# A change to a kernel

A Trainium2 kernel in Tile for eight cores. Each change is traced through the code before it is run; then its result is given, and at the end why.

## The inputs

From the reference program:

~~~python
kernel_name = 'mk_adaln_d1_jaxref_r8_39fba8'
~~~

The reference program's inputs, by name, type and shape, before any split over the cores:

~~~text
L0_attn_x: bfloat16 [1, 2048, 128]
L0_attn_W_attn: bfloat16 [128, 384]
L0_attn_b_attn: bfloat16 [384]
L0_attn_W_proj: bfloat16 [128, 128]
L0_attn_b_proj: bfloat16 [128]
L0_ffn_router_w: bfloat16 [8, 128]
L0_ffn_w1: bfloat16 [8, 512, 128]
L0_ffn_w2: bfloat16 [8, 128, 512]
L0_ffn_expert_scale: bfloat16 [8]
L0_c: bfloat16 [1, 128]
L0_wmod: bfloat16 [128, 768]
~~~

## The kernel

This version passes the check below. Lines that stand in the diff are not repeated here, as marked.

~~~python
import numpy as np
import ml_dtypes
import concourse.bass as bass
import concourse.tile as tile
from concourse import mybir
BF = mybir.dt.bfloat16
F16 = mybir.dt.float16
F32 = mybir.dt.float32
I32 = mybir.dt.int32
U32 = mybir.dt.uint32
ALU = mybir.AluOpType
ACT = mybir.ActivationFunctionType
ENG = mybir.EngineType
T = 2048
NT = 256
NB = 16
H = 16
E = 8
FT = 4
EPS = 1e-5
BIG = 30000.0
def input_shard_spec():
    return {}
def _bf(a):
    return np.ascontiguousarray(a).astype(ml_dtypes.bfloat16)
def _tables():
    p = np.arange(128)
    s = np.arange(128)
    mask = np.zeros((8, 128, 128), np.float16)
    for i in range(8):
        for jl in range(16):
            mask[i, (p % 64) == jl, :] = np.where(s > 8 * jl + i, -BIG, 0.0)
    tq = np.ones((8, 3, NT), np.float16)
    for i in range(8):
        tq[i, 1, :] = -(8 * np.arange(NT) + i)
    cst = np.zeros((128, 128 + 64), np.float16)
    cst[:, 0:128] = np.eye(128)
    for jl in range(16):
        for m in range(4):
            cst[(p % 64) == jl, 128 + 16 * m + jl] = 1.0
    sk = np.ones((2, T), np.float16)
    sk[0] = np.arange(T)
    aux = np.zeros((2, 2, 2, 128), np.float32)
    for rp in range(2):
        for half in range(2):
            r = 2 * rp + half
            aux[0, 0, rp, 64 * half + 32] = 2.0 ** (-4 * r)
            aux[0, 1, rp, 64 * half + 33] = 2.0 ** (-4 * r)
            aux[1, 0, rp, 64 * half + 32] = 1.0
            aux[1, 1, rp, 64 * half + 33] = 1.0
    f32 = np.zeros((128, 12), np.float32)
    for m in range(4):
        q = p % 64
        f32[(q < 32) & (q // 8 == m), m] = 8 ** -0.5
        f32[(q == 32) | (q == 33), m] = 2.0 ** (-(m + 1))
    f32[:, 4:12] = np.arange(8)
    return mask, tq, cst, sk, _bf(aux), f32
def bank_tasks(a, b):
    segs = []
    for kb in range(NB):
        ja = max(a, 16 * kb)
# ... lines 62 to 82 stand in the diff
    x = ins["L0_attn_x"]
    out = outs[0]
    tmask, ttq, tcst, tsk, taux, tf32 = _tables()
    dMask = nc.inline_tensor(tmask, name="tabMask")
    dTq = nc.inline_tensor(ttq, name="tabTq")
    dCst = nc.inline_tensor(tcst, name="tabCst")
    dSk = nc.inline_tensor(tsk, name="tabSk")
    dAux = nc.inline_tensor(taux, name="tabAux")
    dF32 = nc.inline_tensor(tf32, name="tabF32")
    pid = nc.sync.partition_id()
    TILES = [(0, 128), (128, 192), (192, 256)]
    with (
        tc.sbuf_pool(name="w", bufs=1) as W,
        tc.sbuf_pool(name="pp", bufs=3) as PP,
# ... lines 97 to 103 stand in the diff
        def psm(shape, dt, name):
            return PM.tile(shape, dt, tag="m", name=name)
        xf = x[0]
# ... lines 107 to 127 stand in the diff
        nc.gpsimd.dma_start(out=auxl[34:35, 1].rearrange("o r (h c) -> o r h c", h=2)[:, :, :, 0:32],
# ... lines 129 to 150 stand in the diff
        nc.gpsimd.dma_start(out=rw[:], in_=ins["L0_ffn_router_w"][:, :])
        esb = W.tile([128, E], BF, name="esb")
        nc.gpsimd.dma_start(out=esb[:], in_=ins["L0_ffn_expert_scale"].rearrange("(o c) -> o c", o=1).broadcast_to([128, E]))
        w1T = W.tile([128, E, 512], BF, name="w1T")
        w2T = W.tile([128, FT, E, 128], BF, name="w2T")
# ... lines 156 to 267 stand in the diff
        xrB = W.tile([64, 2, 128], F32, name="xrB")
        w2g = W.tile([128, FT, E, 128], BF, name="w2g")
        rwT = W.tile([128, 8], F32, name="rwT")
        id32 = W.tile([128, 128], F32, name="id32")
        def prep_steps():
            scb = W.tile([128, 128], BF, name="scb")
            nc.vector.tensor_copy(scb[:], sc[:].to_broadcast([128, 128]))
            nc.gpsimd.tensor_copy(id32[:], id16)
            idb = W.tile([8, 8], BF, name="idb")
# ... lines 277 to 283 stand in the diff
            gs = W.tile([128, 2, 128], F32, name="gs")
            nc.vector.tensor_copy(gs[:], gp[:])
            g1 = W.tile([128, 2, 128], F32, name="g1")
            nc.gpsimd.tensor_scalar(g1[:], gs[:], 0.0, 2.0, ALU.is_ge, ALU.mult)
            nc.gpsimd.tensor_scalar(g1[:], g1[:], -1.0, None, ALU.add)
            g2 = W.tile([128, 2, 128], F32, name="g2")
            nc.gpsimd.tensor_tensor(g2[:], gs[:], g1[:], ALU.mult)
# ... lines 291 to 297 stand in the diff
            bpp = psm([128, 128], F32, "bpp")
            nc.tensor.matmul(bpp[:], bvb[:], Wp[:], start=True, stop=True)
            bt = W.tile([128, 128], F32, name="bt")
            nc.vector.tensor_tensor(bt[:], bpp[:], bpb[:], ALU.add)
            nc.gpsimd.tensor_tensor(bt[:], bt[:], gg[:, 0, :], ALU.mult)
            nc.gpsimd.tensor_tensor(xrA[:], xo[:, 0, :], bt[:], ALU.add)
# ... lines 304 to 310 stand in the diff
        mineB = W.tile([64, 2, 128], BF, name="mineB")
        def qk(hs):
            task, rp = hs["task"], hs["rp"]
            S = PS.tile([128, 2, 512], F32, tag="s", name="S")
            hs["S"] = S
            off = 0
            for si, (kb, ja, nn) in enumerate(task["segs"]):
                jd = ja - 16 * kb
                for half in range(2):
                    pr = slice(64 * half, 64 * half + 64)
                    nc.tensor.matmul(S[:, half, off:off + 4 * nn], KT[pr, rp, 128 * kb:128 * kb + 128], Qt[pr, rp, :, ja:ja + nn],
                                     start=(si == 0), stop=(jd >= 16), skip_group_check=True)
                if jd < 16:
                    w = 16 - jd
                    for half in range(2):
                        pr = slice(64 * half, 64 * half + 64)
                        nc.tensor.matmul(S[:, half, off:off + 4 * nn].rearrange("p (m j) -> p m j", m=4)[:, :, 0:w], mskt[pr, :], oneh[pr, :, jd:16],
                                         start=False, stop=True, skip_group_check=True)
                off += 4 * nn
            task["tot"] = off
        def ex(hs):
            task, rp = hs["task"], hs["rp"]
            if rp == 0:
                task["P"] = PP.tile([128, 4, 512], BF, tag="p", name="P")
            n = task["tot"]
            nc.scalar.activation(task["P"][:, 2 * rp:2 * rp + 2, 0:n], hs["S"][:, :, 0:n], ACT.Exp)
        def av(task):
            off = 0
            O, a = task["O"], task["a"]
            for (kb, ja, nn) in task["segs"]:
                for m in range(4):
                    for r in range(4):
                        nc.tensor.matmul(O[32 * r:32 * r + 9, m, ja - a:ja - a + nn], Vt[:, kb, 4 * r + m, :], task["P"][:, r, off + m * nn:off + m * nn + nn],
                                         start=(task["first"] and kb == task["segs"][0][0] and m == 0),
                                         stop=(task["last"] and kb == task["segs"][-1][0] and m == 3), skip_group_check=True)
                off += 4 * nn
# ... lines 347 to 435 stand in the diff
                for q in range(ge):
                    e = ge * g + q
                    if e == E - 1:
                        na = mine
# ... lines 440 to 537 stand in the diff
            ib = cc.remote_dma_broadcast_einops(everyB[:], mineB[:], remote_sem=rb, repeat="R p t f -> S p R t f")
            cc.wait_inc(ra, ia, acquire=[everyA[:]])
            cc.wait_inc(rb, ib, acquire=[everyB[:]])
        nc.sync.dma_start(out=out[0, 0:1024, :].rearrange("(p i) c -> p i c", i=8), in_=everyA[:])
        for u in range(2):
            (nc.scalar if u else nc.sync).dma_start(out=out[0, 1024 + 512 * u:1536 + 512 * u, :].rearrange("(p i) c -> p i c", i=8), in_=everyB[:, :, u, :])
~~~

## The check

Each version is built for the chip and then run in the instruction-level simulator with its race detector on. The run must end, and the outputs must be finite and agree with the reference within bounds. A version can fail by a data race, a semaphore race, a deadlock, NaN or inf, wrong values, a read of memory that it has not written, or a refusal by the build. The simulator fills memory that was never written with NaN and refuses most reads of bytes that still belong to an earlier tile. Tile gives a tile its slot at its first write; tiles of one tag take their slots in the order in which the code first writes them, while other ready work may be reordered; a deadlock over slots is found when the kernel is built.

## Change 1, to the kernel above

~~~diff
--- before.py
+++ after.py
@@ -62,21 +62,11 @@
         if ja < b:
             segs.append((kb, ja, b - ja))
     out = []
-    i, k = 0, len(segs) - 1
-    while i <= k:
-        cap = 128
-        cur = [segs[i]]
-        used = segs[i][2]
-        i += 1
-        while i <= k and used + segs[i][2] <= cap:
-            cur.append(segs[i])
-            used += segs[i][2]
-            i += 1
-        while k >= i and used + segs[k][2] <= cap:
-            cur.append(segs[k])
-            used += segs[k][2]
-            k -= 1
-        out.append(cur)
+    for sg in segs:
+        if out and sum(u[2] for u in out[-1]) + sg[2] <= 128:
+            out[-1].append(sg)
+        else:
+            out.append([sg])
     return out
 def kernel(tc, ins, outs):
     nc = tc.nc
@@ -97,7 +87,7 @@
         tc.sbuf_pool(name="wk", bufs=2) as WK,
         tc.psum_pool(name="ps", bufs=2) as PS,
         tc.psum_pool(name="po", bufs=1) as PO,
-        tc.psum_pool(name="pm", bufs=2) as PM,
+        tc.psum_pool(name="pm", bufs=3) as PM,
         nc.allow_non_contiguous_dma(reason="small"),
         nc.allow_low_precision(reason="fp16"),
     ):
@@ -107,21 +97,37 @@
         xn = W.tile([128, NB, 128], BF, name="xn")
         def load_x(eng, c):
             eng.dma_start(out=xn[:, 4 * c:4 * c + 4, :], in_=xf[512 * c:512 * c + 512, :].rearrange("(b p) c -> p b c", p=128))
+        eps0 = W.tile([128, 1], F32, name="eps0")
+        nc.vector.memset(eps0[:], 0.0)
+        eps1 = W.tile([128, 1], F32, name="eps1")
+        nc.scalar.activation(eps1[:], eps0[:], ACT.Exp)
         xo = W.tile([128, 2, 128], BF, name="xo")
         xview = xf.rearrange("(t p i) c -> i p t c", t=2, p=128, i=8)
+        load_x(nc.scalar, 0)
+        nc.sync.dma_start(out=xo[:], in_=xview[bass.ds(pid, 1)].rearrange("o p t c -> (o p) t c"))
         cT = W.tile([128, 1], BF, name="cT")
         nc.scalar.dma_start(out=cT[:], in_=ins["L0_c"].rearrange("o c -> c o"))
-        load_x(nc.sync, 0)
         wm = W.tile([128, 768], BF, name="wm")
         nc.scalar.dma_start(out=wm[:], in_=ins["L0_wmod"][:, :])
-        nc.sync.dma_start(out=xo[:], in_=xview[bass.ds(pid, 1)].rearrange("o p t c -> (o p) t c"))
         Wa = W.tile([128, 384], BF, name="Wa")
         nc.scalar.dma_start(out=Wa[:], in_=ins["L0_attn_W_attn"][:, :])
-        load_x(nc.sync, 1)
         cst = W.tile([128, 192], F16, name="cst")
         nc.gpsimd.dma_start(out=cst[:], in_=dCst[:, :])
         id16 = cst[:, 0:128]
         oneh = cst[:, 128:192].rearrange("p (m j) -> p m j", m=4)
+        tqt = W.tile([35, NT], F16, name="tqt")
+        nc.sync.dma_start(out=tqt[32:35, :], in_=dTq[bass.ds(pid, 1)].rearrange("o r j -> (o r) j"))
+        cf = W.tile([128, 12], F32, name="cf")
+        nc.scalar.dma_start(out=cf[:], in_=dF32[:, :])
+        hm = cf[:, 0:4]
+        io8 = cf[:, 4:12]
+        load_x(nc.sync, 1)
+        mskt = W.tile([128, 128], F16, name="mskt")
+        nc.sync.dma_start(out=mskt[:], in_=dMask[bass.ds(pid, 1)].rearrange("o p s -> (o p) s"))
+        load_x(nc.sync, 2)
+        load_x(nc.sync, 3)
+        xo2 = W.tile([64, 2, 128], BF, name="xo2")
+        nc.sync.dma_start(out=xo2[:], in_=xf.rearrange("(t u p i) c -> i t p u c", t=2, u=2, p=64, i=8)[bass.ds(pid, 1), 1].rearrange("o p u c -> (o p) u c"))
         auxl = W.tile([35, 2, 2, 128], BF, name="auxl")
         nc.gpsimd.memset(auxl[:], 0.0)
         nc.gpsimd.dma_start(out=auxl[32:34], in_=dAux[:, :, :, :].rearrange("q k r m -> k q r m"))
@@ -129,22 +135,16 @@
                             in_=ins["L0_attn_b_attn"][0:128].rearrange("(o r h c) -> o r h c", o=1, r=2, h=2))
         skt = W.tile([34, T], F16, name="skt")
         nc.gpsimd.dma_start(out=skt[32:34, :], in_=dSk[:, :])
-        tqt = W.tile([35, NT], F16, name="tqt")
-        nc.sync.dma_start(out=tqt[32:35, :], in_=dTq[bass.ds(pid, 1)].rearrange("o r j -> (o r) j"))
-        mskt = W.tile([128, 128], F16, name="mskt")
-        nc.sync.dma_start(out=mskt[:], in_=dMask[bass.ds(pid, 1)].rearrange("o p s -> (o p) s"))
-        cf = W.tile([128, 12], F32, name="cf")
-        nc.scalar.dma_start(out=cf[:], in_=dF32[:, :])
-        hm = cf[:, 0:4]
-        io8 = cf[:, 4:12]
-        load_x(nc.sync, 2)
-        load_x(nc.sync, 3)
-        xo2 = W.tile([64, 2, 128], BF, name="xo2")
-        nc.sync.dma_start(out=xo2[:], in_=xf.rearrange("(t u p i) c -> i t p u c", t=2, u=2, p=64, i=8)[bass.ds(pid, 1), 1].rearrange("o p u c -> (o p) u c"))
+        Wqk = W.tile([128, 2, 2, 2, 64], BF, name="Wqk")
+        nc.gpsimd.memset(Wqk[:], 0.0)
+        for q in range(2):
+            nc.gpsimd.tensor_copy(Wqk[:, q, :, :, 0:32], Wa[:, 128 * q:128 * q + 128].rearrange("p (r h c) -> p r h c", r=2, h=2))
         Wp = W.tile([128, 128], BF, name="Wp")
         nc.gpsimd.dma_start(out=Wp[:], in_=ins["L0_attn_W_proj"][:, :])
         bvc = W.tile([128, 1], BF, name="bvc")
         nc.gpsimd.dma_start(out=bvc[:], in_=ins["L0_attn_b_attn"][256:384].rearrange("(c o) -> c o", o=1))
+        Vt = W.tile([128, NB, H, 9], F16, name="Vt")
+        nc.gpsimd.memset(Vt[:, :, :, 8:9], 1.0)
         bpb = W.tile([128, 128], BF, name="bpb")
         nc.gpsimd.dma_start(out=bpb[:], in_=ins["L0_attn_b_proj"].rearrange("(o c) -> o c", o=1).broadcast_to([128, 128]))
         rw = W.tile([8, 128], BF, name="rw")
@@ -156,112 +156,181 @@
         nc.sync.dma_start_transpose(out=w1T[:].rearrange("p e f -> p (e f)"), in_=ins["L0_ffn_w1"].rearrange("e f d -> (e f) d"))
         nc.sync.dma_start_transpose(out=w2T[:].rearrange("p t e d -> p t (e d)"), in_=ins["L0_ffn_w2"].rearrange("e d f -> (e d) f"))
         OA = PO.tile([128, 4, 128], F32, name="OA")
-        OB = PO.tile([128, 4, 128], F32, name="OB")
         nc.vector.memset(OA[:], 0.0)
-        nc.vector.memset(OB[:], 0.0)
-        epst = W.tile([128, 1], F32, name="epst")
-        nc.vector.memset(epst[:], EPS)
-        Vt = W.tile([128, NB, H, 9], F16, name="Vt")
-        nc.gpsimd.memset(Vt[:, :, :, 8:9], 1.0)
-        Wqk = W.tile([128, 2, 2, 2, 64], BF, name="Wqk")
-        nc.gpsimd.memset(Wqk[:], 0.0)
-        for q in range(2):
-            nc.gpsimd.tensor_copy(Wqk[:, q, :, :, 0:32], Wa[:, 128 * q:128 * q + 128].rearrange("p (r h c) -> p r h c", r=2, h=2))
-        ec = W.tile([128, 1], F32, name="ec")
-        nc.scalar.activation(ec[:], cT[:], ACT.Exp, scale=-1.0)
-        ec1 = W.tile([128, 1], F32, name="ec1")
-        nc.vector.tensor_scalar(ec1[:], ec[:], 1.0, None, ALU.add)
-        rc = W.tile([128, 1], F32, name="rc")
-        nc.vector.reciprocal(rc[:], ec1[:])
-        sc = W.tile([128, 1], BF, name="sc")
-        nc.vector.tensor_tensor(sc[:], rc[:], cT[:], ALU.mult)
-        mp = psm([128, 8], F32, "mp")
-        for k in (0, 1, 3, 4):
-            nc.tensor.matmul(mp[:, k:k + 1], wm[:, 128 * k:128 * k + 128], sc[:], start=True, stop=True)
-        mod = W.tile([128, 6], F32, name="mod")
-        nc.vector.tensor_copy(mod[:, 0:2], mp[:, 0:2])
-        nc.vector.tensor_copy(mod[:, 3:5], mp[:, 3:5])
-        ca1 = W.tile([128, 2], F32, name="ca1")
-        nc.vector.tensor_scalar(ca1[:, 0:1], mod[:, 1:2], 1.0, None, ALU.add)
-        nc.vector.tensor_scalar(ca1[:, 1:2], mod[:, 4:5], 1.0, None, ALU.add)
         NS = NB + 2
+        IDX_O = (0, 5)
+        def kidx(kb):
+            return 1 + kb if kb < 4 else 2 + kb
         bn = W.tile([128, NS, 6], F32, name="bn")
-        dd = W.tile([128, NS], F32, name="dd")
-        mm = W.tile([128, NS], F32, name="mm")
-        d2 = W.tile([128, NS], F32, name="d2")
-        vv = W.tile([128, NS], F32, name="vv")
-        mean = W.tile([128, NS], F32, name="mean")
-        lnv = W.tile([128, NS], F32, name="lnv")
-        rs = W.tile([128, NS], F32, name="rs")
+        sv = {k: W.tile([128, NS], F32, name="sv" + k) for k in ("dd", "mm", "d2", "vv", "mean", "a0", "b0", "c0", "a1", "b1", "rs")}
+        ii = W.tile([128, NS], I32, name="svi")
+        yi = W.tile([128, NS], I32, name="svy")
         xh = W.tile([128, NS, 128], F16, name="xh")
         def src(b):
-            return xo[:, b, :] if b < 2 else xn[:, b - 2, :]
-        def stats(lo, hi):
-            for b in range(lo, hi):
-                nc.vector.bn_stats(bn[:, b, :], src(b))
-            g = slice(lo, hi)
-            nc.vector.tensor_tensor(dd[:, g], bn[:, g, 1], bn[:, g, 4], ALU.subtract)
-            nc.vector.tensor_tensor(mm[:, g], bn[:, g, 2], bn[:, g, 5], ALU.add)
-            nc.vector.tensor_tensor(d2[:, g], dd[:, g], dd[:, g], ALU.mult)
-            nc.vector.scalar_tensor_tensor(mean[:, g], dd[:, g], 0.5, bn[:, g, 4], ALU.mult, ALU.add)
-            nc.vector.scalar_tensor_tensor(vv[:, g], d2[:, g], 32.0, mm[:, g], ALU.mult, ALU.add)
-            nc.scalar.activation(lnv[:, g], vv[:, g], ACT.Ln, scale=1.0 / 128, bias=epst[:])
-            nc.scalar.activation(rs[:, g], lnv[:, g], ACT.Exp, scale=-0.5)
+            if b in IDX_O:
+                return xo[:, IDX_O.index(b), :]
+            return xn[:, b - 1 if b < 5 else b - 2, :]
+        def bstat(b):
+            nc.vector.bn_stats(bn[:, b, :], src(b))
+        def stats_ops(g):
+            V = nc.vector
+            t = {k: v[:, g] for k, v in sv.items()}
+            V.tensor_tensor(t["dd"], bn[:, g, 1], bn[:, g, 4], ALU.subtract)
+            V.scalar_tensor_tensor(t["mm"], bn[:, g, 2], 128 * EPS, bn[:, g, 5], ALU.add, ALU.add)
+            yield
+            V.tensor_tensor(t["d2"], t["dd"], t["dd"], ALU.mult)
+            V.scalar_tensor_tensor(t["mean"], t["dd"], 0.5, bn[:, g, 4], ALU.mult, ALU.add)
+            yield
+            V.scalar_tensor_tensor(t["vv"], t["d2"], 32.0, t["mm"], ALU.mult, ALU.add)
+            yield
+            V.tensor_scalar(ii[:, g], t["vv"].bitcast(I32), 1, None, ALU.logical_shift_right)
+            yield
+            V.tensor_scalar(yi[:, g], ii[:, g], -1.0, float(0x5F3759DF), ALU.mult, ALU.add)
+            yield
+            y0 = yi[:, g].bitcast(F32)
+            V.tensor_tensor(t["a0"], y0, y0, ALU.mult)
+            yield
+            V.scalar_tensor_tensor(t["b0"], t["a0"], -0.5, t["vv"], ALU.mult, ALU.mult)
+            yield
+            V.scalar_tensor_tensor(t["c0"], t["b0"], 1.5, y0, ALU.add, ALU.mult)
+            yield
+            V.tensor_tensor(t["a1"], t["c0"], t["c0"], ALU.mult)
+            yield
+            q = float(np.sqrt(128.0))
+            V.scalar_tensor_tensor(t["b1"], t["a1"], -0.5 * q, t["vv"], ALU.mult, ALU.mult)
+            yield
+            V.scalar_tensor_tensor(t["rs"], t["b1"], 1.5 * q, t["c0"], ALU.add, ALU.mult)
+            yield
         def norm(eng, b):
-            eng.tensor_scalar(xh[:, b, :], src(b), mean[:, b:b + 1], rs[:, b:b + 1], ALU.subtract, ALU.mult)
+            eng.tensor_scalar(xh[:, b, :], src(b), sv["mean"][:, b:b + 1], sv["rs"][:, b:b + 1], ALU.subtract, ALU.mult)
         hT = W.tile([128, T], F16, name="hT")
         hTo = W.tile([128, NT], F16, name="hTo")
         KT = W.tile([128, 2, T], F16, name="KT")
         Qt = W.tile([128, 2, 4, NT], F16, name="Qt")
-        def kv_steps(c, acts):
+        ec1 = W.tile([128, 1], F32, name="ec1")
+        rc = W.tile([128, 1], F32, name="rc")
+        sc = W.tile([128, 1], BF, name="sc")
+        ec = W.tile([128, 1], F32, name="ec")
+        mod = W.tile([128, 6], F32, name="mod")
+        ca1 = W.tile([128, 2], F32, name="ca1")
+        def kaux(kp, rp, s):
+            nc.tensor.matmul(kp, auxl[32:34, 0, rp, :], skt[32:34, s], start=True, stop=False, skip_group_check=True)
+        def kmain(kp, rp, s):
+            nc.tensor.matmul(kp, Wqk[:, 1, rp].rearrange("p h c -> p (h c)"), hT[:, s], start=False, stop=True, skip_group_check=True)
+        def vproj(b0, nb, eng):
+            vp = psm([128, nb, 128], F32, f"vp{b0}")
+            for u in range(nb):
+                b = b0 + u
+                nc.tensor.matmul(vp[:, u, :], hT[:, 128 * b:128 * b + 128], Wa[:, 256:384], start=True, stop=True)
+            ov = Vt[:, b0:b0 + nb, :, 0:8].rearrange("p b h d -> p (b h) d")
+            iv = vp[:].rearrange("p b (h d) -> p (b h) d", d=8)
+            if eng is nc.scalar:
+                nc.scalar.copy(ov, iv)
+            else:
+                eng.tensor_copy(ov, iv)
+        def qaux(qp, rp, t):
+            nc.tensor.matmul(qp, auxl[32:35, 1, rp, :], tqt[32:35, 128 * t:128 * t + 128], start=True, stop=False)
+        def qmain(qp, rp, t):
+            nc.tensor.matmul(qp, Wqk[:, 0, rp].rearrange("p h c -> p (h c)"), hTo[:, 128 * t:128 * t + 128], start=False, stop=True)
+        def qevac(qp, rp, t):
+            nc.vector.tensor_tensor(Qt[:, rp, :, 128 * t:128 * t + 128], qp.unsqueeze(1).to_broadcast([128, 4, 128]), hm.unsqueeze(2).to_broadcast([128, 4, 128]), ALU.mult)
+        with tc.manual_schedule(engines={ENG.PE, ENG.Activation, ENG.DVE}):
+            nc.scalar.activation(ec[:], cT[:], ACT.Exp, scale=-1.0)
+            for b in (1, 2, 3, 4):
+                bstat(b)
+            nc.vector.tensor_scalar(ec1[:], ec[:], 1.0, None, ALU.add)
+            bstat(0)
+            nc.vector.reciprocal(rc[:], ec1[:])
+            so = stats_ops(slice(0, 5))
+            next(so)
+            nc.vector.tensor_tensor(sc[:], rc[:], cT[:], ALU.mult)
+            next(so)
+            qp = PS.tile([128, 2, 2, 128], F32, tag="s", name="qp")
+            kp0 = PS.tile([128, 2, 512], F32, tag="s", name="kp0")
+            mp = psm([128, 8], F32, "mp")
+            for k in (0, 1, 3, 4):
+                nc.tensor.matmul(mp[:, k:k + 1], wm[:, 128 * k:128 * k + 128], sc[:], start=True, stop=True)
+            kaux(kp0[:, 0, :], 0, slice(0, 512))
+            kaux(kp0[:, 1, :], 1, slice(0, 512))
+            next(so)
+            next(so)
+            next(so)
+            nc.vector.tensor_copy(mod[:, 0:2], mp[:, 0:2])
+            next(so)
+            nc.vector.tensor_copy(mod[:, 3:5], mp[:, 3:5])
+            next(so)
+            nc.vector.tensor_scalar(ca1[:, 0:1], mod[:, 1:2], 1.0, None, ALU.add)
+            next(so)
+            nc.vector.tensor_scalar(ca1[:, 1:2], mod[:, 4:5], 1.0, None, ALU.add)
+            for _ in so:
+                pass
+            for b in (0, 1, 2, 3, 4):
+                norm(nc.vector, b)
+            otp = psm([128, NT], F16, "otp")
+            tp = psm([128, 512], F16, "tp0")
+            nc.tensor.transpose(otp[:, 0:128], xh[:, 0, :], id16)
+            nc.scalar.activation(hTo[:, 0:128], otp[:, 0:128], ACT.Identity, scale=ca1[:, 0:1], bias=mod[:, 0:1])
+            for u in range(4):
+                nc.tensor.transpose(tp[:, 128 * u:128 * u + 128], xh[:, 1 + u, :], id16)
+                if u == 1:
+                    for rp in range(2):
+                        qaux(qp[:, rp, 0, :], rp, 0)
+                        qmain(qp[:, rp, 0, :], rp, 0)
+                    nc.scalar.activation(hT[:, 0:256], tp[:, 0:256], ACT.Identity, scale=ca1[:, 0:1], bias=mod[:, 0:1])
+            qevac(qp[:, 0, 0, :], 0, 0)
+            nc.scalar.activation(hT[:, 256:512], tp[:, 256:512], ACT.Identity, scale=ca1[:, 0:1], bias=mod[:, 0:1])
+            kmain(kp0[:, 0, 0:256], 0, slice(0, 256))
+            kmain(kp0[:, 1, 0:256], 1, slice(0, 256))
+            nc.scalar.copy(KT[:, 0, 0:256], kp0[:, 0, 0:256])
+            qevac(qp[:, 1, 0, :], 1, 0)
+            nc.scalar.copy(KT[:, 1, 0:256], kp0[:, 1, 0:256])
+            kmain(kp0[:, 0, 256:512], 0, slice(256, 512))
+            kmain(kp0[:, 1, 256:512], 1, slice(256, 512))
+            nc.vector.tensor_copy(KT[:, :, 256:512], kp0[:, :, 256:512])
+            vproj(0, 4, nc.vector)
+        def kv_steps(c):
             tp = psm([128, 512], F16, f"tp{c}")
             for u in range(4):
-                nc.tensor.transpose(tp[:, 128 * u:128 * u + 128], xh[:, 2 + 4 * c + u, :], id16)
+                nc.tensor.transpose(tp[:, 128 * u:128 * u + 128], xh[:, kidx(4 * c + u), :], id16)
             s = slice(512 * c, 512 * c + 512)
             nc.vector.tensor_scalar(hT[:, s], tp[:], ca1[:, 0:1], mod[:, 0:1], ALU.mult, ALU.add)
-            yield
+            yield 2
             for rp in range(2):
                 kp = psm([128, 512], F32, f"kp{c}{rp}")
-                nc.tensor.matmul(kp[:], Wqk[:, 1, rp].rearrange("p h c -> p (h c)"), hT[:, s], start=True, stop=False)
-                nc.tensor.matmul(kp[:], auxl[32:34, 0, rp, :], skt[32:34, s], start=False, stop=True)
-                if acts and rp == 1:
-                    nc.scalar.copy(KT[:, rp, s], kp[:])
-                else:
-                    nc.vector.tensor_copy(KT[:, rp, s], kp[:])
-                yield
-            vp = psm([128, 4, 128], F32, f"vp{c}")
-            for u in range(4):
-                b = 4 * c + u
-                nc.tensor.matmul(vp[:, u, :], hT[:, 128 * b:128 * b + 128], Wa[:, 256:384], start=True, stop=True)
-            ov = Vt[:, 4 * c:4 * c + 4, :, 0:8].rearrange("p b h d -> p (b h) d")
-            iv = vp[:].rearrange("p b (h d) -> p (b h) d", d=8)
-            if acts:
-                nc.scalar.copy(ov, iv)
-            else:
-                nc.vector.tensor_copy(ov, iv)
-            yield
-        stats(0, 6)
-        for b in (1, 0, 2, 3, 4, 5):
-            norm(nc.vector, b)
-        otp = psm([128, NT], F16, "otp")
-        for t in (1, 0):
-            nc.tensor.transpose(otp[:, 128 * t:128 * t + 128], xh[:, t, :], id16)
-        nc.scalar.activation(hTo[:], otp[:], ACT.Identity, scale=ca1[:, 0:1], bias=mod[:, 0:1])
-        qp = PS.tile([128, 2, NT], F32, tag="s", name="qp")
-        for rp in range(2):
-            nc.tensor.matmul(qp[:, rp, :], Wqk[:, 0, rp].rearrange("p h c -> p (h c)"), hTo[:], start=True, stop=False)
-            nc.tensor.matmul(qp[:, rp, :], auxl[32:35, 1, rp, :], tqt[32:35, :], start=False, stop=True)
-        for _ in kv_steps(0, True):
-            pass
-        for t in (1, 0):
+                kaux(kp[:], rp, s)
+                kmain(kp[:], rp, s)
+                nc.vector.tensor_copy(KT[:, rp, s], kp[:])
+                yield 1
+            vproj(4 * c, 4, nc.vector)
+            yield 1
+        def early_steps():
+            for b in range(5, 10):
+                bstat(b)
+            for _ in stats_ops(slice(5, 10)):
+                pass
+            for b in (6, 7, 8, 9, 5):
+                norm(nc.gpsimd if b == 9 else nc.vector, b)
+            yield 3
+            yield from kv_steps(1)
+            otp = psm([128, 128], F16, "otp1")
+            nc.tensor.transpose(otp[:], xh[:, 5, :], id16)
+            nc.vector.tensor_scalar(hTo[:, 128:256], otp[:], ca1[:, 0:1], mod[:, 0:1], ALU.mult, ALU.add)
+            yield 1
+            qp = psm([128, 2, 128], F32, "qp1")
             for rp in range(2):
-                j = slice(128 * t, 128 * t + 128)
-                nc.vector.tensor_tensor(Qt[:, rp, :, j], qp[:, rp, j].unsqueeze(1).to_broadcast([128, 4, 128]), hm.unsqueeze(2).to_broadcast([128, 4, 128]), ALU.mult)
-        stats(6, NS)
-        dmy = W.tile([128, 1], F32, name="dmy")
-        nc.scalar.activation(dmy[:], rs[:, NS - 1:NS], ACT.Tanh)
-        for b in range(6, NS):
-            norm(nc.gpsimd, b)
+                qaux(qp[:, rp, :], rp, 1)
+                qmain(qp[:, rp, :], rp, 1)
+            for rp in range(2):
+                qevac(qp[:, rp, :], rp, 1)
+            for b in range(10, NS):
+                bstat(b)
+            for _ in stats_ops(slice(10, NS)):
+                pass
+            for b in range(10, NS):
+                norm(nc.gpsimd if b % 4 == 3 else nc.vector, b)
+            yield 4
+            yield from kv_steps(2)
+            yield from kv_steps(3)
         gg = W.tile([128, 2, 128], F32, name="gg")
         Wpg = W.tile([128, 128], F16, name="Wpg")
         xrA = W.tile([128, 128], F32, name="xrA")
@@ -277,7 +346,7 @@
             nc.vector.tensor_copy(idb[:], cst[0:8, 0:8])
             bvb = W.tile([128, 128], F16, name="bvb")
             nc.vector.tensor_copy(bvb[:], bvc[:].to_broadcast([128, 128]))
-            yield
+            yield 1
             gp = psm([128, 2, 128], F32, "gp")
             nc.tensor.matmul(gp[:, 0, :], scb[:], wm[:, 256:384], start=True, stop=True)
             nc.tensor.matmul(gp[:, 1, :], scb[:], wm[:, 640:768], start=True, stop=True)
@@ -291,7 +360,7 @@
             nc.gpsimd.tensor_scalar(g2[:], g2[:], 0.25, None, ALU.max)
             nc.gpsimd.tensor_tensor(gg[:], g2[:], g1[:], ALU.mult)
             nc.gpsimd.tensor_tensor(Wpg[:], Wp[:], gg[:, 0, :], ALU.mult)
-            yield
+            yield 1
             rwp = psm([128, 8], BF, "rwp")
             nc.tensor.transpose(rwp[:], rw[:], idb[:])
             nc.vector.tensor_copy(rwT[:], rwp[:])
@@ -304,7 +373,7 @@
             nc.gpsimd.tensor_tensor(xrB[:], xo2[:], bt[0:64, :].unsqueeze(1).to_broadcast([64, 2, 128]), ALU.add)
             nc.gpsimd.tensor_tensor(w2g[:].rearrange("p t e d -> p (t e) d"), w2T[:].rearrange("p t e d -> p (t e) d"),
                                     gg[:, 1, :].unsqueeze(1).to_broadcast([128, FT * E, 128]), ALU.mult)
-            yield
+            yield 1
         everyA = W.tile([128, 8, 128], BF, name="everyA")
         everyB = W.tile([64, 8, 2, 128], BF, name="everyB")
         mineA = W.tile([128, 128], BF, name="mineA")
@@ -347,89 +416,97 @@
         def tasks_of(k):
             a, b = TILES[k]
             lst = bank_tasks(a, b)
-            O = (OA, OB, OA)[k]
+            O = OA
             return [dict(segs=s, O=O, a=a, tile=k, first=(i == 0), last=(i == len(lst) - 1)) for i, s in enumerate(lst)]
-        def post_steps(k, zp=None, final=False):
+        lock = []
+        def post_steps(k, final=False):
             a, b = TILES[k]
             n = b - a
-            O = (OA, OB, OA)[k]
             nm = f"t{k}"
+            V = nc.vector
             xr = xrA[:] if k == 0 else xrB[:, k - 1, :]
             mine = mineA[:] if k == 0 else mineB[:, k - 1, :]
             Os = W.tile([128, 4, n], F32, name=nm + "Os")
             if final:
-                nc.vector.tensor_copy(Os[:, 0:2, :], O[:, 0:2, 0:n])
-                nc.scalar.copy(Os[:, 2:4, :], O[:, 2:4, 0:n])
+                V.tensor_copy(Os[:, 0:2, :], OA[:, 0:2, 0:n])
+                nc.scalar.copy(Os[:, 2:4, :], OA[:, 2:4, 0:n])
             else:
-                nc.vector.tensor_copy(Os[:], O[:, :, 0:n])
-            yield
+                V.tensor_copy(Os[:], OA[:, :, 0:n])
+            yield 2
             OT = psm([n, 4, 4, 32], F32, nm + "OT")
             for m in range(4):
                 nc.tensor.transpose(OT[:, m, :, :].rearrange("p r c -> p (r c)"), Os[:, m, :], id32[:])
             rec = W.tile([n, 4, 4], F32, name=nm + "rec")
-            nc.vector.reciprocal(rec[:], OT[:, :, :, 8])
+            V.reciprocal(rec[:], OT[:, :, :, 8])
             Y = W.tile([n, 4, 4, 8], F16, name=nm + "Y")
-            nc.vector.tensor_tensor(Y[:].rearrange("p r m d -> p m r d"), OT[:, :, :, 0:8], rec[:].unsqueeze(3).to_broadcast([n, 4, 4, 8]), ALU.mult)
-            yield
+            V.tensor_tensor(Y[:].rearrange("p r m d -> p m r d"), OT[:, :, :, 0:8], rec[:].unsqueeze(3).to_broadcast([n, 4, 4, 8]), ALU.mult)
+            yield 2
             yp = psm([128, n], F16, nm + "yp")
             nc.tensor.transpose(yp[:], Y[:].rearrange("p r m d -> p (r m d)"), cst[0:n, 0:n])
             yT = W.tile([128, n], F16, name=nm + "yT")
-            nc.vector.tensor_copy(yT[:], yp[:])
-            yield
+            V.tensor_copy(yT[:], yp[:])
+            yield 1
             ap_ = psm([n, 128], F32, nm + "ap")
             nc.tensor.matmul(ap_[:], yT[:], Wpg[:], start=True, stop=True)
             x1 = W.tile([n, 128], F32, name=nm + "x1")
-            nc.vector.tensor_tensor(x1[:], ap_[:], xr, ALU.add)
+            V.tensor_tensor(x1[:], ap_[:], xr, ALU.add)
             b6 = W.tile([n, 6], F32, name=nm + "b6")
-            nc.vector.bn_stats(b6[:], x1[:])
+            V.bn_stats(b6[:], x1[:])
             mv = W.tile([n, 2], F32, name=nm + "mv")
-            nc.vector.bn_aggr(mv[:], b6[:])
+            V.bn_aggr(mv[:], b6[:])
             v2 = W.tile([n, 1], F32, name=nm + "v2")
-            nc.vector.tensor_scalar(v2[:], mv[:, 1:2], EPS, None, ALU.add)
-            yield
+            V.tensor_scalar(v2[:], mv[:, 1:2], EPS, None, ALU.add)
+            yield 1
             ii = W.tile([n, 1], I32, name=nm + "ni")
-            nc.vector.tensor_scalar(ii[:], v2[:].bitcast(I32), 1, None, ALU.logical_shift_right)
+            V.tensor_scalar(ii[:], v2[:].bitcast(I32), 1, None, ALU.logical_shift_right)
             yi = W.tile([n, 1], I32, name=nm + "ny")
-            nc.vector.tensor_scalar(yi[:], ii[:], -1.0, float(0x5F3759DF), ALU.mult, ALU.add)
+            V.tensor_scalar(yi[:], ii[:], -1.0, float(0x5F3759DF), ALU.mult, ALU.add)
             y_ = yi[:].bitcast(F32)
             for it in range(2):
                 t1 = W.tile([n, 1], F32, name=nm + f"na{it}")
-                nc.vector.tensor_tensor(t1[:], y_, y_, ALU.mult)
+                V.tensor_tensor(t1[:], y_, y_, ALU.mult)
                 t2 = W.tile([n, 1], F32, name=nm + f"nb{it}")
-                nc.vector.scalar_tensor_tensor(t2[:], t1[:], -0.5, v2[:], ALU.mult, ALU.mult)
+                V.scalar_tensor_tensor(t2[:], t1[:], -0.5, v2[:], ALU.mult, ALU.mult)
+                yield 1
                 y2 = W.tile([n, 1], F32, name=nm + f"nc{it}")
-                nc.vector.scalar_tensor_tensor(y2[:], t2[:], 1.5, y_, ALU.add, ALU.mult)
+                V.scalar_tensor_tensor(y2[:], t2[:], 1.5, y_, ALU.add, ALU.mult)
                 y_ = y2[:]
-                yield
             xq = W.tile([n, 128], F32, name=nm + "xq")
-            nc.vector.tensor_scalar(xq[:], x1[:], mv[:, 0:1], y_, ALU.subtract, ALU.mult)
-            yield
+            V.tensor_scalar(xq[:], x1[:], mv[:, 0:1], y_, ALU.subtract, ALU.mult)
+            yield 2
             hp = psm([128, n], F32, nm + "hp")
             nc.tensor.transpose(hp[:], xq[:], id32[0:n, 0:n])
             hB = W.tile([128, n], BF, name=nm + "hB")
-            nc.vector.tensor_scalar(hB[:], hp[:], ca1[:, 1:2], mod[:, 3:4], ALU.mult, ALU.add)
             hF = W.tile([128, n], F32, name=nm + "hF")
-            nc.vector.tensor_scalar(hF[:], hp[:], ca1[:, 1:2], mod[:, 3:4], ALU.mult, ALU.add)
-            yield
+            V.tensor_scalar(hB[:], hp[:], ca1[:, 1:2], mod[:, 3:4], ALU.mult, ALU.add)
+            if final:
+                nc.scalar.activation(hF[:], hp[:], ACT.Identity, scale=ca1[:, 1:2], bias=mod[:, 3:4])
+            else:
+                V.tensor_scalar(hF[:], hp[:], ca1[:, 1:2], mod[:, 3:4], ALU.mult, ALU.add)
+            yield 2
             ge = 512 // (4 * n)
             NG = E // ge
-            pool_z = zp if zp is not None else PM
-            ztag = "s" if zp is not None else "m"
+            st = {"acc": x1[:], "z": {}, "hh": {}}
             def zmm(g):
-                z = pool_z.tile([128, ge, FT, n], F32, tag=ztag, name=nm + "z")
+                z = PS.tile([128, 512], F32, tag="s", name=nm + "z") if final else psm([128, 512], F32, nm + "z")
+                st["z"][g] = z
+                zz = z[:].rearrange("p (g f t) -> p g f t", g=ge, f=FT)
                 for q in range(ge):
                     for f in range(FT):
-                        nc.tensor.matmul(z[:, q, f, :], w1T[:, ge * g + q, 128 * f:128 * f + 128], hB[:], start=True, stop=True)
-                return z
-            def act(z):
-                th = WK.tile([128, ge, FT, n], BF, tag="th", name=nm + "th")
+                        nc.tensor.matmul(zz[:, q, f, :], w1T[:, ge * g + q, 128 * f:128 * f + 128], hB[:], start=True, stop=True)
+            def act(g):
+                z = st["z"][g]
+                th = WK.tile([128, 512], BF, tag="th", name=nm + "th")
                 nc.scalar.activation(th[:], z[:], ACT.Tanh, scale=0.5)
                 hh = WK.tile([128, ge, FT, n], BF, tag="hh", name=nm + "hh")
-                nc.vector.scalar_tensor_tensor(hh[:].rearrange("p g f t -> p (g f t)"), th[:].rearrange("p g f t -> p (g f t)"), 1.0, z[:].rearrange("p g f t -> p (g f t)"), ALU.add, ALU.mult)
-                return hh
-            st = {"acc": x1[:]}
-            def ymm(g, hh):
-                y = psm([n, ge, 128], F32, nm + "y")
+                V.scalar_tensor_tensor(hh[:].rearrange("p g f t -> p (g f t)"), th[:], 1.0, z[:], ALU.add, ALU.mult)
+                st["hh"][g] = hh
+            def ymm(g):
+                hh = st["hh"][g]
+                if final:
+                    y = psm([n, ge, 128], F32, nm + "y")[:]
+                else:
+                    y = st["z"][g][0:n, 0:128 * ge].rearrange("p (g c) -> p g c", g=ge)
                 for q in range(ge):
                     for f in range(FT):
                         nc.tensor.matmul(y[:, q, :], hh[:, q, f, :], w2g[:, f, ge * g + q, :], start=(f == 0), stop=(f == FT - 1))
@@ -440,98 +517,105 @@
                     else:
                         na_t = W.tile([n, 128], F32, name=nm + f"acc{e}")
                         na = na_t[:]
-                    nc.vector.scalar_tensor_tensor(na, y[:, q, :], cb[:, e:e + 1], st["acc"], ALU.mult, ALU.add)
+                    V.scalar_tensor_tensor(na, y[:, q, :], cb[:, e:e + 1], st["acc"], ALU.mult, ALU.add)
                     st["acc"] = na
             lp = psm([n, 8], F32, nm + "lp")
+            if final:
+                zmm(0)
             nc.tensor.matmul(lp[:], hF[:], rwT[:], start=True, stop=True)
             if final:
-                zq = [zmm(0), zmm(1)]
+                zmm(1)
+                act(0)
             L = W.tile([n, 8], F32, name=nm + "L")
-            nc.vector.tensor_copy(L[:], lp[:])
+            V.tensor_copy(L[:], lp[:])
             m8 = W.tile([n, 8], F32, name=nm + "m8")
-            nc.vector.max(m8[:], L[:])
+            V.max(m8[:], L[:])
             nm1 = W.tile([n, 1], F32, name=nm + "nm1")
-            nc.vector.tensor_scalar(nm1[:], m8[:, 0:1], -1.0, None, ALU.mult)
+            V.tensor_scalar(nm1[:], m8[:, 0:1], -1.0, None, ALU.mult)
             ix = W.tile([n, 8], U32, name=nm + "ix")
-            nc.vector.max_index(ix[:], m8[:], L[:])
+            V.max_index(ix[:], m8[:], L[:])
             ixf = W.tile([n, 2], F32, name=nm + "ixf")
-            nc.vector.tensor_copy(ixf[:], ix[:, 0:2])
-            yield
+            V.tensor_copy(ixf[:], ix[:, 0:2])
+            yield 2
             ee = W.tile([n, 8], F32, name=nm + "ee")
             Z = W.tile([n, 1], F32, name=nm + "Z")
             nc.scalar.activation(ee[:], m8[:], ACT.Exp, bias=nm1[:], accum_out=Z[:])
             rz = W.tile([n, 1], F32, name=nm + "rz")
-            nc.vector.reciprocal(rz[:], Z[:])
+            V.reciprocal(rz[:], Z[:])
             de = W.tile([n, 1], F32, name=nm + "de")
-            nc.vector.tensor_scalar(de[:], ee[:, 1:2], 1.0, rz[:], ALU.subtract, ALU.mult)
-            if final:
-                hq = [act(zq[0])]
-            yield
+            V.tensor_scalar(de[:], ee[:, 1:2], 1.0, rz[:], ALU.subtract, ALU.mult)
+            yield 2
             eg = W.tile([n, 1], F32, name=nm + "eg")
             nc.scalar.activation(eg[:], de[:], ACT.Exp)
             if final:
-                hq.append(act(zq[1]))
+                act(1)
             eg1 = W.tile([n, 1], F32, name=nm + "eg1")
-            nc.vector.tensor_scalar(eg1[:], eg[:], 1.0, None, ALU.add)
+            V.tensor_scalar(eg1[:], eg[:], 1.0, None, ALU.add)
             tw = W.tile([n, 2], F32, name=nm + "tw")
-            nc.vector.reciprocal(tw[:, 0:1], eg1[:])
-            nc.vector.tensor_tensor(tw[:, 1:2], tw[:, 0:1], eg[:], ALU.mult)
+            V.reciprocal(tw[:, 0:1], eg1[:])
+            V.tensor_tensor(tw[:, 1:2], tw[:, 0:1], eg[:], ALU.mult)
             c1 = W.tile([n, 8], F32, name=nm + "c1")
-            nc.vector.tensor_scalar(c1[:], io8[0:n], ixf[:, 0:1], tw[:, 0:1], ALU.is_equal, ALU.mult)
+            V.tensor_scalar(c1[:], io8[0:n], ixf[:, 0:1], tw[:, 0:1], ALU.is_equal, ALU.mult)
             c2 = W.tile([n, 8], F32, name=nm + "c2")
-            nc.vector.tensor_scalar(c2[:], io8[0:n], ixf[:, 1:2], tw[:, 1:2], ALU.is_equal, ALU.mult)
+            V.tensor_scalar(c2[:], io8[0:n], ixf[:, 1:2], tw[:, 1:2], ALU.is_equal, ALU.mult)
             c3 = W.tile([n, 8], F32, name=nm + "c3")
-            nc.vector.tensor_tensor(c3[:], c1[:], c2[:], ALU.add)
+            V.tensor_tensor(c3[:], c1[:], c2[:], ALU.add)
             cb = W.tile([n, 8], F32, name=nm + "cb")
-            nc.vector.scalar_tensor_tensor(cb[:], c3[:], 0.5, esb[0:n], ALU.mult, ALU.mult)
+            V.scalar_tensor_tensor(cb[:], c3[:], 0.5, esb[0:n], ALU.mult, ALU.mult)
             if final:
                 for g in range(NG):
+                    ymm(g)
                     if g + 2 < NG:
-                        zq.append(zmm(g + 2))
-                    ymm(g, hq[g])
-                    if g + 2 < NG:
-                        hq.append(act(zq[g + 2]))
-            else:
-                z = zmm(0)
-                yield
-                for g in range(NG):
-                    hh = act(z)
-                    yield
-                    ymm(g, hh)
-                    if g + 1 < NG:
-                        z = zmm(g + 1)
-                    yield
-            yield
-        tA, tB, tC = tasks_of(0), tasks_of(1), tasks_of(2)
-        seq = tB[0:2] + tA + tB[2:] + tC
+                        zmm(g + 2)
+                        act(g + 2)
+                yield 1
+                return
+            while lock and lock[0] != k:
+                yield 1
+            lock.append(k)
+            slots = {}
+            for g in range(NG):
+                slots.setdefault(2 * g, []).append((zmm, g))
+                slots.setdefault(2 * g + 2, []).insert(0, (act, g))
+                slots.setdefault(2 * g + 3, []).insert(0, (ymm, g))
+            for t in range(max(slots) + 1):
+                for f, g in slots.get(t, []):
+                    f(g)
+                yield 1
+            lock.pop()
+        seq = tasks_of(0) + tasks_of(1) + tasks_of(2)
         halves = [dict(task=t, rp=rp) for t in seq for rp in range(2)]
-        bg = []
-        def bgstep():
-            while bg:
-                try:
-                    next(bg[0])
-                    return
-                except StopIteration:
-                    bg.pop(0)
-        bg.extend([kv_steps(1, False), prep_steps(), kv_steps(2, False), kv_steps(3, False)])
-        with tc.manual_schedule(engines={ENG.PE, ENG.Activation}):
+        streams = []
+        def start(gen, slot):
+            streams.append([gen, slot])
+        def bgstep(slot):
+            for st in list(streams):
+                if st[1] <= slot:
+                    try:
+                        st[1] = slot + next(st[0])
+                    except StopIteration:
+                        streams.remove(st)
+        start(early_steps(), 0)
+        start(prep_steps(), 1)
+        with tc.manual_schedule(engines={ENG.PE, ENG.Activation, ENG.DVE}):
             qk(halves[0])
             qk(halves[1])
+            pend = None
             for i, hs in enumerate(halves):
                 ex(hs)
                 if i + 2 < len(halves):
-                    need = max(s[0] for s in halves[i + 2]["task"]["segs"])
                     qk(halves[i + 2])
                 if hs["rp"] == 1:
                     t = hs["task"]
                     av(t)
                     if t["last"] and t["tile"] < 2:
-                        bg.append(post_steps(t["tile"]))
-                bgstep()
-            while bg:
-                bgstep()
-            for _ in post_steps(2, zp=PS, final=True):
-                pass
+                        start(post_steps(t["tile"]), i)
+                bgstep(i)
+            i = len(halves)
+            start(post_steps(2, final=True), i)
+            while streams:
+                bgstep(i)
+                i += 1
         with tc.collective(replica_groups=[list(range(8))], shared_outs=[everyA[:], everyB[:]], sems=2) as cc:
             ra, rb = cc.sems
             ia = cc.remote_dma_broadcast_einops(everyA[:], mineA[:], remote_sem=ra, repeat="R p f -> S p R f")
~~~

### Trace

1. Hunks in order.
 - `bank_tasks`: sequential packing, cap 128.
 - `PM` bufs 2 to 3.
 - DMAs and memsets reordered; `eps0`/`eps1` added; `Wqk`, `Vt` moved up.
 - `OB` removed, all tiles use `OA`; statistics rewritten as `stats_ops`; `xh` reindexed through `kidx`; a first manual-schedule block uses `qp`, `kp0` (tag s) and `mp`, `otp`, `tp0`, `vp0` (tag m).
 - `kv_steps`, `early_steps` and `prep_steps` yield slot delays.
 - `post_steps`: `z` moves to tag m, or tag s when final; `y` is written over `z`; `lock` added.
 - Main loop: slot-timed streams, DVE also under manual order.

2. PSUM space. Tag s is 4 KiB, two banks, by 2 bufs: 4 banks. `OA` is [4,128] F32, 2 KiB: 1 bank. Tag m is at most 2 KiB by 3: 3 banks. The sum is 8, exactly the eight banks the Trainium skill's PSUM page gives. It fits.

3. `bank_tasks`. Tile 0 has widths 128,112,96,80,64,48,32,16, giving [128],[112],[96],[80],[64,48],[32,16]: 6 tasks. Tile 1 has kb 0..8 of 64, then 48,32,16: pairs (0,1)..(6,7),(8,9),(10,11): 6. Tile 2 has kb 0..12 of 64, then 48,32,16: 8. That makes 40 halves. Width times 4 is at most 512 columns, one bank per half of `S`. The first task always opens with kb 0 over the full tile width, so the `start` at m == 0 clears each quadrant's bits and m = 1..3 overwrite. Later segments accumulate or land on clear columns.

4. Is KT read in code before it is written, now that the order is timed? Trip: `bgstep(0)` runs the stats and norms and yields 3. `bgstep(3)` writes `hT` for c = 1 and yields 2. `bgstep(5)` writes KT rp 0, `bgstep(6)` rp 1, `bgstep(7)` Vt 4..7. Task 4 (kb 4,5) is halves 8 and 9; `qk(halves[8])` is coded at i=6, after `bgstep(5)`, and `qk(halves[9])` at i=7, after `bgstep(6)`. The margin is a single trip and it holds. `av` of task 4 at i=9 follows slot 7.

5. Middle and last. Slot 8 writes `hTo[:,128:256]`; slot 9 writes Qt columns 128..255; tile 1's first `qk` (half 12) comes at i=10. Slot 13 starts c=2: KT at 15 and 16, Vt at 17; kb 8 is first wanted by half 20 at i=18. c=3 fills KT at 20 and 21, Vt at 22; kb 12 is wanted by half 36 at i=34. Tile 0 wants only kb 0..3 early, and the first block writes KT 0:512, Vt 0..3 and Qt 0:128. Every read has a prior writer.

6. Reindexing. `src(0)`=xo 0, `src(1..4)`=xn 0..3, `src(5)`=xo 1, `src(6)`=xn 4, `src(17)`=xn 15. `kidx(3)`=4, `kidx(4)`=6, `kidx(15)`=17. The slices 0:5, 5:10 and 10:18 cover all 18, and each has its `bstat` before `stats_ops`. The eight `next(so)` calls are fewer than the 11 yields, so no StopIteration.

7. Does the new rsqrt give the right scale? `vv` = 32·dd² + M2 sums + 128·EPS = 128(var+eps). The seed uses the shift and constant form of `post_steps`. `c0` is one Newton step; `rs` = c0·(1.5q − 0.5q·c0²·vv) with q=√128, so `rs` tends to √128/√vv = 1/√(var+eps). Two steps leave an error far below fp16 resolution. Correct.

8. Accumulation bits in `kp0`. `kaux` with start=True writes all 512 columns of each bank and sets their bits; `kmain` adds 0:256, then 256:512, with start=False. Nothing else issues `start` in those two banks between. ACT reads 0:256 of a bank between the two PE writes; Tile serializes same-bank pairs of two engines within a tensor. In `qp`, one bank, the rp 0 group ends at `qmain` before the rp 1 `start` clears the bits, which leaves data intact.

9. `OA` shared by three tiles. `start(post_steps(0), 11)` and `bgstep(11)` run the `Os` copy at i=11, ahead of tile 1's first `av` at i=13, so the copy is traced before the overwrite and the write-after-read dependency follows. Rows 9..31 of each quadrant keep the memset zeros, since a matmul does not touch data in unnamed partitions. Finite.

10. Tag m deadlock? In the non-final loop `zmm` sits at t=2g, `act` at 2g+2, `ymm` at 2g+3. At t=2g+2 the live tiles are z_g and z_{g+1}, because `ymm(g-1)` was at 2g+1. That is two slots; `lock` keeps tiles 0 and 1 from both holding them. Every other m tile (`tp`, `otp1`, `kp`, `vp`, `qp1`, `OT`, `yp`, `ap`, `hp`, `lp`, final `y`, `gp`, `rwp`, `bpp`) is consumed inside the step that writes it. In the first block `mp`, `otp`, `tp0` fill three, and `vp0` follows after `mp` was read into `mod`. Closed.

11. Tag `hh`, 2 bufs, with final and tile 1 interleaved? Tile 0 enters its loop at slot 27 and releases at 45. Tile 1 starts at 23, reaches the lock at 39, enters at 45: acts at 47,49,51,53, `ymm` at 48,50,52,54. Final starts at 40: `act(0)` at 52, `act(1)` at 56. At 53 the holders are final hh0 and tile 1's hh3; hh3 is gone at 54, before 56. Two at most. At 56, `act(2)` comes after `ymm(0)`. Closed.

12. `y` over `z`: `ymm` matmuls overwrite z[0:n,0:128·ge] after the `hh` op read all of z; the same tile carries that dependency. For n=64, ge=2 gives 256 columns; for n=128, ge=1 gives 128. Final's tag s `z`: z2 takes z0's slot after `act(0)`, and all `S` tiles are consumed.

13. Operand legality. GpSimd gets only SBUF operands in `norm`. New DVE ops take at most one PSUM tensor (`z` with `th` in SBUF). PSUM writes from DVE are only the F32 memset. `eps1` is never read; `eps0` is written first. All `bass.ds(pid, 1)` loads remain on `nc.sync`.

14. Prep. Its four steps run at i=1..4, before `Wpg`, `xrA`, `w2g` and `rwT` are wanted from slot 16 on. Some middle lines are left out; the printed ones read names that exist.

15. Weighing: no fault was followed to a failure. The riskiest new access is `qk(halves[9])` reading KT of bank 4 at i=7, closed by `KT[:, rp, s]` being written at `bgstep(6)`. The remaining risk is slot pressure in tags m and hh, where the counts stay within 3 and 2. The forecast is a pass.

Verdict before the run: it passes the check (chance of passing: 83 in 100).

### Result

The version passed the check.

## Why change 1 passed

A near version deadlocked:

~~~text
concourse.bass_interp.DeadlockException: Deadlock detected!
Tile t1z_1615 (needed by I-1616, InstMatmult from kernel.py::502) is waiting for a slot of tag 'm' of pool 'pm' (bufs=3); all of that tag's slots are held by t0z_1564, t0z_1606, t1z_1584.
If the tiles on a line above must be live at the same time, raise bufs= for their tag or give some of them another tag.
Core 0, ins I-1617, InstMatmult from kernel.py::502 deadlocked waiting for instruction I-1616, InstMatmult from kernel.py::502 to start in instruction I-1617
Core 0, ins I-1618, InstMatmult from kernel.py::502 deadlocked waiting for instruction I-1617, InstMatmult from kernel.py::502 to start in instruction I-1618
[cut]
~~~

From that version to this one (the hunks that bear on the fault; 3 others are left out):

~~~diff
--- before.py
+++ after.py
@@ -426,4 +419,5 @@
             O = OA
             return [dict(segs=s, O=O, a=a, tile=k, first=(i == 0), last=(i == len(lst) - 1)) for i, s in enumerate(lst)]
+        lock = []
         def post_steps(k, final=False):
             a, b = TILES[k]
@@ -577,4 +571,7 @@
                 yield 1
                 return
+            while lock and lock[0] != k:
+                yield 1
+            lock.append(k)
             slots = {}
             for g in range(NG):
@@ -586,4 +583,5 @@
                     f(g)
                 yield 1
+            lock.pop()
         seq = tasks_of(0) + tasks_of(1) + tasks_of(2)
         halves = [dict(task=t, rp=rp) for t in seq for rp in range(2)]
~~~

The place likeliest to break is tag 'm' of `PM`, three slots, once the non-final expert loops of tiles 0 and 1 both take their `z` from it. One loop holds two: `zmm` of group g+1 is coded at t = 2g+2, `ymm` of group g only at 2g+3. Two loops at once need four.

Without the lock they overlap. Tile 0 enters its loop at slot 27 and makes its last `ymm` at 44; tile 1 reaches its own loop at 39. At slot 41 tile 0 holds groups 6 and 7, tile 1 holds group 0 and asks for group 1. The near version's message shows this set: `t1z_1615` waits while `t0z_1564`, `t0z_1606` and `t1z_1584` hold all three slots; matching the ids to groups is likely, not printed. Under manual order on PE the refused matmul is coded before the `ymm` calls of slot 42 that would free a slot.

`while lock and lock[0] != k`, `lock.append(k)` and `lock.pop()` hold tile 1 back until slot 45, after tile 0's last `ymm`. Then at most two `z` tiles live in tag 'm', and the third slot serves the short-lived tiles. The deciding rule, slots per tag against live tiles, comes from the message and the code.

On a chip. No chip run of this version is shown, and a pass in the simulator leaves that open.

The trace in hindsight. The forecast was right. Step 10 decided it: two live `z` tiles per loop, three slots, and `lock` to keep tiles 0 and 1 apart; step 11 supplies the slot times, which recount correctly. Step 14 is false in "Its four steps run at i=1..4": `prep_steps` has three yields, so its work runs at i=1..3 and the call at i=4 only ends it. It is also false in "Some middle lines are left out": the diff hunks and printed context together give all of `prep_steps`. Step 1 is false in "`z` moves to tag m, or tag s when final": the version before the change already took `z` from `PM` under tag m, or from `PS` under tag s when final; what is new is that `y` goes over `z`, and only in the non-final loops. None of these alters the finding. The pass settles, for the simulator, the doubt over slot pressure in tags m and hh that step 15 left.

To carry over. When a change lets two generator streams draw from one PSUM tag under manual order, add up the tiles of both that are live at each slot time against `bufs`, and find the line that keeps the streams apart.
